# A change to a kernel

A Trainium2 kernel in raw Bass. Each change is traced through the code before it is run; then its result is given, and at the end why.

## The kernel

This version passes the check below. Parts that the changes do not touch are left out, as marked.

~~~python
from contextlib import ExitStack
import numpy as np
import concourse.bass as bass
from concourse import mybir
F32 = mybir.dt.float32
F32R = mybir.dt.float32r
I32 = mybir.dt.int32
U8 = mybir.dt.uint8
BF16 = mybir.dt.bfloat16
ALU = mybir.AluOpType
ACT = mybir.ActivationFunctionType
AX = mybir.AxisListType.X
P = 128
NB = 8
S = 512
NT = 4
D = 256
H = 16
DH = 64
NN = NB * NT
EPS = 1e-5
# ... lines 22 to 24 left out
E8, M = 8, 128
NS_E = 2 * NN + E8
# ... lines 27 to 32 stand in the diff
    matmul = transpose = activation = tensor_tensor = tensor_scalar = tensor_copy = tensor_reduce = op
    tensor_tensor_reduce = scalar_tensor_tensor = reciprocal = bn_stats = bn_aggr = memset = affine_select = op
    dma_start = indirect_dma_start = then_inc = drain = op
# ... lines 36 to 41 left out
        self.idle, self.over, self.count, self.landed = {True: [], False: []}, set(), {}, []
# ... lines 43 to 52 left out
    def did(self, name, *key):
        step = 16 if name[:2] in ("d_", "i_") else 1
        if not self.real:
            if name not in self.sem:
                self.begin(name)
            assert name not in self.over, name
            i = self.sem[name][0]
            self.count[i] += step
            assert key not in self.value[name], (name, key)
            self.value[name][key] = self.count[i]
        return self.sem[name][1], step
# ... lines 64 to 73 left out
    def wait_ge(self, *conds):
        if not self.c.real:
            return
        want = {}
        flat = list(conds)
        while flat:
            x = flat.pop(0)
            if isinstance(x, list):
                flat = x + flat
            elif x is not None:
                i, sem = self.c.sem[x[0]]
                v = self.c.value[x[0]][x[1:]]
                if v > max(self.seen.get(i, 0), want.get(i, (0, 0))[0]):
                    want[i] = (v, sem)
        for i, (v, sem) in want.items():
            self.e.wait_ge(sem, v)
            self.seen[i] = v
class Cell:
    def __init__(self, ap, *over):
        self.ap, self.over = ap, list(over)
class Use:
    def __init__(self, i, cell):
        self.i, self.ap, self.room = i, cell.ap, cell.over
class Ring:
    def __init__(self, cells):
        self.cells = [c if isinstance(c, Cell) else Cell(c) for c in cells]
        self.n, self.taken = 0, {}
    def take(self, key, *over):
        if key not in self.taken:
            i = self.n % len(self.cells)
            self.n += 1
            self.taken[key] = Use(i, self.cells[i])
            self.cells[i].over = list(over)
        return self.taken[key]
    def of(self, key):
        return self.taken[key] if key in self.taken else Use(0, self.cells[0])
class Arena:
    def __init__(self, nc, start, end):
        self.nc, self.start, self.pos, self.end = nc, start, start, end
    def __call__(self, name, shape, dt=F32):
        size = int(np.prod(shape[1:])) * mybir.dt.size(dt)
        at = (self.pos + 31) // 32 * 32
        self.pos = at + size
        assert self.pos <= self.end, (name, self.pos, self.end)
        return self.nc.alloc_sbuf_tensor_at(name, list(shape), dt, offset=at)
# ... lines 119 to 127 left out
def at(name, *key):
    return (name, *key)
# ... lines 130 to 154 left out
def cols(t):
    return t[tuple(slice(None) for _ in t.shape)]
# ... lines 157 to 204 left out
def last_heads():
# ... lines 206 to 208 left out
    one = list(weave((head_middle(b, 0), 11), (head_middle(b, 1), 11), (head_front(b, 2), 2))) + list(head_front(b, 3))
    two = list(weave((head_middle(b, 2), 11), (head_middle(b, 3), 11), (head_back(b, 0), 3), (head_back(b, 1), 3)))
    return start, one, two, list(weave((head_back(b, 2), 3), (head_back(b, 3), 3)))
CLEARS = 32
def order_one():
    out = [("ln_x", 0), ("norm_x", 0), ("fold_key",), ("turn_x", 0, 0), ("turn_x", 0, 1), ("keys", 0), ("vals", 0),
           ("fold_value",), ("queries", 0, 0)]
    half = H // 2
    last = NB * half
    def step(m):
# ... lines 219 to 222 left out
        turn = lambda *lots: [("turn_p", o[0], 2 * o[1] + j, lot) for j, lot in lots] if old else []
# ... lines 224 to 230 left out
        end = done and d[1] == half - 1
# ... lines 232 to 260 left out
    sb, top = Arena(nc, k.base, k.split), Arena(nc, k.split, k.hi)
# ... lines 262 to 310 left out
    k.ob.cells[0].over = [at("nvwo_mm", 0)]
    k.zt = top("zt", [P, D])
# ... lines 313 to 316 left out
        cell.over = [at("wn1", 0), at("wn1", 1)]
    for step, *key in k.order1 + k.tail1:
        if step in ("hs", "hv"):
# ... lines 320 to 327 left out
def ln_tiles(sb, tag, n):
    return [dict(st=sb(f"{tag}st{i}", [P, NT, 6]), mv=sb(f"{tag}mv{i}", [P, NT, 2]),
                 ve=sb(f"{tag}ve{i}", [P, NT]), rs=sb(f"{tag}rs{i}", [P, NT])) for i in range(n)]
def sync_one(k, sp, w):
    ins, did = k.ins, k.c.did
# ... lines 333 to 359 left out
def sync_one_steps(k, sp, w, order):
    ins, did = k.ins, k.c.did
    xv = ins["x"].rearrange("b (t p) d -> b p t d", p=P)
    for step, *key in order:
        if step == "keys":
            b = key[0]
            if b + 1 < NB:
                w.wait_ge(at("turn_x", b, 0), at("turn_x", b, 1))
                sp.dma_start(cols(k.xin), xv[b + 1]).then_inc(*did("d_xin", b + 1))
            m8 = k.mrow.of(b)
            w.wait_ge(m8.room)
            sp.dma_start(m8.ap[:, :], ins["mask"][b:b + 1, :].bitcast(U8).broadcast_to([P, S])).then_inc(*did(f"d_mrow{b % 2}", b))
        elif step == "x_last":
            for t in range(NT):
                sp.dma_start(x1_tile(k, NB - 1, t), ins["x"][NB - 1, t * P:(t + 1) * P, :]).then_inc(*did("d_xl", t))
        elif step == "turn_o" and key[0] < NB - 1:
# ... lines 376 to 378 left out
            sp.dma_start(x.ap[:, :], ins["x"][b, t * P:(t + 1) * P, :]).then_inc(*did(f"d_xr{t % 2}", b, t))
        elif step == "x1":
            b, t = key
            w.wait_ge(at("x1", b, t))
            sp.dma_start(k.x1d[b * NT + t], x1_tile(k, b, t)).then_inc(*did(f"d_x1_{t % 2}", b, t))
def tensor_one(k, pe, w, order):
    did, ident = k.c.did, k.ident
# ... lines 386 to 443 left out
                          start=False, stop=True, tile_position=(DH * j, 0)).then_inc(*did("S", b, p, t, j))
# ... lines 445 to 540 left out
    did = k.c.did
# ... lines 542 to 591 left out
                dv.tensor_tensor_reduce(pb.ap[:, j, SEG[t]:SEG[t] + n], rS.of(("S", b, p, t, j)).ap[:, 0:n],
                                        k.bias[:, h, CAUSAL[t]:CAUSAL[t + 1]], -1.0, sn.ap[:, t, h:h + 1], ALU.add, ALU.min,
                                        ms.ap[:, 0, j, t:t + 1]).then_inc(*did("ttr", b, p, t, j))
# ... lines 595 to 626 left out
                dv.tensor_scalar(k.hn[:, 2 * u + j, :], k.acc[u][:, j * D:(j + 1) * D], n["mv"][:, j, 0:1], n["rs"][:, j:j + 1],
                                 ALU.subtract, ALU.mult).then_inc(*did("norm_o", b, 2 * u + j))
# ... lines 629 to 633 left out
        elif step in ("hs", "hv"):
# ... lines 635 to 666 left out
def ln_stats(k, dv, w, tag, key, n, srcs):
    did = k.c.did
    for i, s in enumerate(srcs):
        dv.bn_stats(n["st"][:, i, :], s).then_inc(*did(tag + "_st", *key, i))
    for i in range(len(srcs)):
        w.wait_ge(at(tag + "_st", *key, i))
        dv.bn_aggr(n["mv"][:, i, :], n["st"][:, i, :]).then_inc(*did(tag + "_ag", *key, i))
    w.wait_ge(at(tag + "_ag", *key, len(srcs) - 1))
    dv.tensor_scalar(n["ve"][:, 0:len(srcs)], n["mv"][:, 0:len(srcs), 1], EPS, None, ALU.add).then_inc(*did(tag + "_ve", *key))
# ... lines 676 to 686 left out
        one, two = q3[:, 4 * u:4 * u + 4, :].unsqueeze(2).broadcast_to([P, 4, H, 16]), k3.unsqueeze(1).broadcast_to([P, 4, H, 16])
# ... lines 688 to 691 left out
        one, two = s3[:, 4 * u:4 * u + 4, :].unsqueeze(2).broadcast_to([P, 4, 16, H]), v3.unsqueeze(1).broadcast_to([P, 4, 16, H])
# ... lines 693 to 711 left out
    did = k.c.did
# ... lines 713 to 813 left out
    did = k.c.did
# ... lines 815 to 825 left out
            po.tensor_tensor(n["rs"][:, 0:NT], n["ve"][:, 0:NT], k.mhalf[:, 0:NT], ALU.pow).then_inc(*did("lnx_rs", *key))
            w.wait_ge(at("minus", 0))
            po.tensor_tensor(k.nmr[:, :], n["mv"][:, :, 0], k.minus[:, :], ALU.mult).then_inc(*did("lnx_ne", *key))
            w.wait_ge(at("lnx_rs", *key), at("lnx_ne", *key))
            po.tensor_tensor(k.nmr[:, :], k.nmr[:, :], n["rs"][:, 0:NT], ALU.mult).then_inc(*did("lnx_nm", *key))
# ... lines 831 to 833 left out
            po.tensor_tensor(n["rs"][:, 0:2], n["ve"][:, 0:2], k.mhalf[:, 0:2], ALU.pow).then_inc(*did("lno_rs", *key))
        elif step == "clear" and key[0] == 0:
            po.memset(k.zt[:, :], 0.0).then_inc(*did("zero", 0))
        elif step in ("hs", "hv"):
# ... lines 838 to 851 left out
GT = GB * NT
LOT = ((0, 3 * NT), (3 * NT, NN - NT), (NN - NT, NN))
# ... lines 854 to 858 left out
SENT = (1, 1, 2, 1, 2, 2, 1, 2, 0, 2, 1)
def order_tail():
    start, one, two, end = last_heads()
    turns = [("r_init",)] + [(x, b) for b in range(NB - 1) for x in ("r_turn", "r_score", "r_back")]
    rows = [[("scatter", n) for n in range(*lots)] for lots in LOT]
    early = rows[0] + rows[1]
# ... lines 865 to 875 left out
    for n, part in enumerate(two):
# ... lines 877 to 881 left out
        early = early[SENT[n]:]
    out += chain
    for part in end:
        out += part + [next(share)] + early[:2]
        early = early[2:]
    out += early
    b = NB - 1
    out += [("r_turn", b), ("r_score", b), ("r_back", b)] + routes(LAST)[:-1] + [next(share), ("count", LAST)]
# ... lines 890 to 896 stand in the diff
    k.exc, k.inc = [None] * len(LOT), [None] * len(LOT)
    k.order2 = order_two(share)
    k.yd = nc.dram_tensor("y_scratch", [NN, P, D], F32).ap()
    k.yed = nc.dram_tensor("ye_scratch", [NS_E * P, D], F32).ap()
    k.wt = sb("ew_wt", [P, 2, E8])
    k.wg = sb("ew_wg", [DH, E8])
# ... lines 903 to 908 stand in the diff
    k.upper = sb("ew_upper", [P, P])
    k.thr = sb("ew_thr", [P, 2 * NN])
    k.iota = sb("ew_iota", [P, NS_E])
# ... lines 912 to 924 left out
    k.tot = sb("e_tot", [P, 4, E8])
# ... lines 926 to 936 left out
    k.kk = Ring([low(f"e_kk{i}", [P, 2, 2, M]) for i in range(3)])
    k.aS = Ring([low(f"e_aS{i}", [P, 2, P]) for i in range(3)])
    k.eys = Ring([low(f"e_ys{i}", [P, 2, D]) for i in range(3)])
    k.bank = [Cell(k.ps[:, i, :]) for i in range(8)]
# ... lines 941 to 945 left out
    at_ = Arena(nc, k.base, k.base + 17 * 1024)
# ... lines 947 to 953 left out
    k.mb1 = at_("mw_b1", [P, D])
    k.mx = at_("m_x", [P, NT, D])
# ... lines 956 to 960 left out
def sync_two(k, sp, w, order):
    did, ins = k.c.did, k.ins
    def load(name, i, dst, src):
        sp.dma_start(dst, src).then_inc(*did("d_" + name, i))
    for step, *key in order:
        if step == "e_weights":
# ... lines 967 to 974 left out
            load("shared", 1, cols(k.su), ins["sh_up"].rearrange("(c p) m -> p c m", p=P))
            load("shared", 2, cols(k.sd), ins["sh_down"].rearrange("(c p) m -> p c m", p=P))
            load("tables", 0, cols(k.upper), ins["c_upper"])
# ... lines 978 to 983 stand in the diff
            load("mw", 7, cols(k.mwv), ins["wi_v"].rearrange("(c p) n -> p c n", p=P))
            load("mw", 1, cols(k.mbqk), ins["bi_qk"])
            load("mw", 2, cols(k.mbv), row(ins["bi"][2 * D:3 * D]))
# ... lines 987 to 992 left out
        elif step == "e_load":
            for x in range(E8):
                g4 = k.gu[:, x, :].rearrange("p (c k m) -> p c k m", c=2, k=2)
                sp.dma_start(g4[:, :, 0, :], ins["moe_gate"][x].rearrange("(c p) m -> p c m", p=P)).then_inc(*did("d_gu", 2 * x))
                sp.dma_start(g4[:, :, 1, :], ins["moe_up"][x].rearrange("(c p) m -> p c m", p=P)).then_inc(*did("d_gu", 2 * x + 1))
                sp.dma_start(k.dn[:, x, :], ins["moe_down"][x]).then_inc(*did("d_dn", x))
        elif step == "shared":
            i = key[0]
            if i >= 3 and i % 2 == 1:
# ... lines 1002 to 1007 stand in the diff
                y = k.eys.of(j - 3)
                w.wait_ge(at("e_yc", j - 3))
                sp.dma_start(k.yed[pairs_of(j - 3), :].rearrange("(u p) d -> p u d", p=P), y.ap[:, :, :]).then_inc(*did(f"d_eys{(j - 3) % 3}", j - 3))
def tensor_two(k, pe, w, order):
    did, ident = k.c.did, k.ident
# ... lines 1013 to 1119 left out
def vector_two(k, dv, w, order):
    did = k.c.did
    for step, *key in order:
# ... lines 1123 to 1129 left out
        elif step in ("r_soft", "r_rank", "r_cnt", "r_oh"):
# ... lines 1131 to 1153 left out
        elif step == "count":
# ... lines 1155 to 1160 stand in the diff
            i = key[0] - 1
# ... lines 1162 to 1182 left out
def wide8(t, n):
    return t.unsqueeze(1).broadcast_to([P, n, E8])
def count(k, dv, w, g):
    did = k.c.did
    n0, n1 = LOT[g]
# ... lines 1188 to 1199 left out
    inc, exc, row = c[a], c[1 - a], c[2]
# ... lines 1201 to 1223 left out
def slots(k, dv, w):
    did = k.c.did
    n = 2 * NN
    tot, nt, first, base = [k.tot[:, i, :] for i in range(4)]
# ... lines 1228 to 1240 left out
    te, own, at_ = [k.tev[:, i, :] for i in range(3)]
# ... lines 1242 to 1260 left out
    did = k.c.did
    n0, n1 = LOT[g]
    n, row = 2 * (n1 - n0), k.cum[g][2]
# ... lines 1264 to 1272 left out
def route(k, dv, w, step, g):
    did = k.c.did
    n0, n1 = LOT[g]
    GT = n1 - n0
# ... lines 1277 to 1293 left out
        own = lv.unsqueeze(3).broadcast_to([P, GT, E8, E8])
# ... lines 1295 to 1300 left out
        prior = k.before[:, :, :].unsqueeze(1).broadcast_to([P, GT, E8, E8])
# ... lines 1302 to 1312 left out
    did = k.c.did
# ... lines 1314 to 1363 left out
    did = k.c.did
# ... lines 1365 to 1384 left out
G4 = 4
# ... lines 1386 to 1391 left out
def period(b):
# ... lines 1393 to 1430 left out
    if b == NB - 3:
        load = [x for e in range(E8) for x in (("g_w1", e), ("g_w2", e))] + [("g_b1",)]
# ... lines 1433 to 1456 left out
def order_three():
    first = lambda b: [x for part in fetch_steps(b).values() for x in part]
# ... lines 1459 to 1465 left out
def setup_three(k, nc, ins):
    sb = Arena(nc, k.end2, k.hi)
# ... lines 1468 to 1471 left out
    at_y = (sb.pos + 31) // 32 * 32
    k.yT = sb("m_yT", [P, 2, S])
    k.myg = Ring([sb(f"m_yg{i}", [P, D]) for i in range(4)])
    at_q = sb.pos
    k.q2 = Ring([sb(f"m_q{i}", [P, S]) for i in range(12)])
    at_k = sb.pos
    k.k2 = Ring([sb(f"m_k{i}", [P, S]) for i in range(12)])
    for i in range(12):
        k.k2.cells[i].over = [at("m_k0", i)]
    at_v = sb.pos
    k.va = Ring([sb(f"m_va{i}", [P, NT, H, 32]) for i in range(3)])
    for i in range(3):
        k.va.cells[i].over = [at("m_va1", i)]
    k.mmx = Ring([sb(f"m_mx{i}", [P, NT, P]) for i in range(3)])
    for i in range(3):
        k.mmx.cells[i].over = [at("m_mx0", i)]
    at_p = sb.pos
    k.pt = Ring([sb(f"m_pt{i}", [P, G4, S]) for i in range(2)])
    k.of = sb("m_of", [P, S])
# ... lines 1491 to 1495 left out
    end = (sb.pos + 31) // 32 * 32
# ... lines 1497 to 1499 left out
    done = [at("m_exp", NB - 1, G4 - 1, NT - 1, j) for j in range(2)]
# ... lines 1501 to 1510 stand in the diff
    return dict(st=n["st"][:, t:t + 1, :], mv=n["mv"][:, t:t + 1, :], ve=n["ve"][:, t:t + 1], rs=n["rs"][:, t:t + 1])
# ... lines 1512 to 1514 left out
    did, ins = k.c.did, k.ins
# ... lines 1516 to 1548 left out
def tensor_three(k, pe, w, order):
    did, ident = k.c.did, k.ident
    for step, *key in order:
# ... lines 1552 to 1575 left out
        elif step == "m_max":
            b, g, t, half = key
            ring, q, kk = score_ring(k, b), k.q2.of((b, g)), k.k2.of((b, g))
# ... lines 1579 to 1653 left out
def vector_three(k, dv, w, order):
    did = k.c.did
    for step, *key in order:
# ... lines 1657 to 1670 left out
                dv.scalar_tensor_tensor(k.mx[:, t, :], y.ap[:, :], k.egate[:, n:n + 1], k.mx[:, t, :], ALU.mult, ALU.add).then_inc(*did("m_ga", b, t, u))
# ... lines 1672 to 1709 left out
        elif step == "f_norm":
            b, t = key
            z, n = k.zb[t].of((b, t)), tile_norm(k, t)
# ... lines 1713 to 1719 stand in the diff
def scalar_three(k, ac, w, order):
    did, ins = k.c.did, k.ins
    for step, *key in order:
        if step == "m_init":
            w.wait_ge(at("d_mw", 6))
            for i in range(12):
                ac.activation(k.k2.cells[i].ap[:, :], k.mbqk[:, G4 + 1:G4 + 2].broadcast_to([P, S]), ACT.Copy).then_inc(*did("m_k0", i))
# ... lines 1727 to 1732 left out
        elif step == "p_qk":
# ... lines 1734 to 1736 left out
            ac.activation(u.ap[:, :], one_bank(prep_ring(k, b).of(("qk", b, g)).ap), ACT.Identity, bias=k.mbq[:, g:g + 1],
                          scale=k.mbqk[:, G4:G4 + 1]).then_inc(*did("m_qkc", b, g))
# ... lines 1739 to 1754 left out
def gpsimd_three(k, po, w, order):
    did = k.c.did
    for step, *key in order:
# ... lines 1758 to 1774 left out
        elif step == "f_out":
# ... lines 1776 to 1778 left out
            po.tensor_tensor(n["rs"][:, 0:1], n["ve"][:, 0:1], k.mhalf[:, 0:1], ALU.pow).then_inc(*did("lnm_rs", b, t))
        elif step == "f_norm" and key[0] < NB - 1:
            b, t = key
            z = k.zb[t].of((b, t))
            w.wait_ge(at("m_xn", b, t))
# ... lines 1784 to 1815 stand in the diff
    k.cw = e["mx"]("h_cw", [P, NN, E8])
    k.hoh = e["mx"]("h_oh", [P, NN, E8])
# ... lines 1818 to 1831 stand in the diff
    k.hupper = e["end"]("hw_upper", [P, P])
    k.hthr = e["end"]("hw_thr", [P, NN])
# ... lines 1834 to 1858 stand in the diff
        sp.dma_start(dst, src).then_inc(*did("d_" + name, i))
    for step, *key in order:
        if step == "h_tables":
# ... lines 1862 to 1867 left out
            load("htab", 0, cols(k.hbefore), ins["c_before"])
            load("htab", 1, cols(k.hupper), ins["c_upper"])
            load("htab", 2, cols(k.hthr), ins["c_thr"][:, 0:NN])
# ... lines 1871 to 1900 stand in the diff
        if step == "h_turn":
            b = key[0]
            for c in range(2):
                m = k.hA.take(("turn", b, c), at("h_xT", b, c))
                w.wait_ge(at(f"d_hx2{b}", 0) if b < NB - 2 else at("m_lb" if b < NB - 1 else "m_lv", b, NT - 1), m.room)
# ... lines 1906 to 1908 left out
        elif step == "h_score":
            b = key[0]
# ... lines 1911 to 1917 stand in the diff
            l = k.hlgT.of(b)
            g = hlot(b)
            if b * NT == HLOT[g][0]:
# ... lines 1921 to 1927 left out
        elif step == "h_count":
# ... lines 1929 to 1932 left out
            w.wait_ge(at("h_oh", g), at("d_htab", 4), at("h_ones", 0), m.room)
            pe.matmul(m.ap[:, 0:n], k.hupper[:, :], flat, start=True, stop=True).then_inc(*did("hc_mm", g, 0))
            pe.matmul(m.ap[:, 256:256 + n], k.hones[:, :], flat, start=True, stop=True).then_inc(*did("hc_mm", g, 1))
        elif step == "h_expert":
            j = key[0]
# ... lines 1938 to 1946 stand in the diff
            if 0 <= j - 1 < NS_H:
# ... lines 1948 to 1956 left out
            if 0 <= j - 3 < NS_H:
# ... lines 1958 to 1963 left out
                i.then_inc(*did("h_o", n))
            if 0 <= j - 2 < NS_H:
                n = j - 2
                q, m = k.hhb.of(n), k.hT4.take(("e", n), at("h_relu", n))
                w.wait_ge(at("h_hb", n), m.room)
# ... lines 1969 to 1981 stand in the diff
        if step == "h_tables":
# ... lines 1983 to 1985 left out
        elif step == "h_count":
# ... lines 1987 to 1994 stand in the diff
                n = j - 1
                w.wait_ge(at("h_tei", 0))
                k.hreg_v[n] = dv.value_load(k.htei[0:1, n:n + 1], min_val=0, max_val=E8 - 1)
                q = k.hhb.take(n, at("h_hT_t", n))
                w.wait_ge(at("h_h", n), at("d_hw", E8, 0), q.room)
# ... lines 2000 to 2036 stand in the diff
# ... lines 2037 to 2044 left out
    inc, exc, row_ = c[a], c[1 - a], c[2]
# ... lines 2046 to 2065 left out
    dv.tensor_copy(k.hsposi[:, n0:n1], k.hspos[:, n0:n1]).then_inc(*did("hc_pos", g))
    k.exch[g], k.inch[g] = exc, inc
def hslots(k, dv, w):
    did = k.c.did
    tot, nt, first, base = [k.htot[:, i, :] for i in range(HLAST, HLAST + 4)]
    n = HLOT[HLAST][1] - HLOT[HLAST][0]
    w.wait_ge(at("hc_more", HLAST))
    dv.tensor_tensor(tot, k.htot[:, HLAST - 1, :], k.inch[HLAST][:, n - 1, :], ALU.add).then_inc(*did("hs_tot", 0))
    w.wait_ge(at("hs_tot", 0))
    dv.tensor_tensor(k.hmore[:, :, :], tot.unsqueeze(2).broadcast_to([P, E8, NN]),
                     k.hthr[:, :].unsqueeze(1).broadcast_to([P, E8, NN]), ALU.is_gt).then_inc(*did("hs_tot", 1))
    w.wait_ge(at("hs_tot", 1))
    dv.tensor_reduce(nt, k.hmore[:, :, :], AX, ALU.add).then_inc(*did("hs_tot", 2))
    w.wait_ge(at("hs_tot", 2))
    dv.tensor_tensor(k.hmore[:, :, 0:E8], k.hbefore[:, :, :], wide8(nt, E8), ALU.mult).then_inc(*did("hs_tot", 3))
# ... lines 2081 to 2118 stand in the diff
    G, X, n = 4, 2, n1 - n0
    l, s_, wv = k.hlg[:, n0:n1, :], k.hsm[:, :, n0:n1, :], k.cw[:, n0:n1, :]
# ... lines 2121 to 2125 left out
    w.wait_ge(at("m_AV", NB - 2, G4 - 1, NT - 1), at("m_mT", NB - 1, G4 - 1))
# ... lines 2127 to 2168 left out
    dv.tensor_tensor(pairs[:, :, :, 1], quad(7), pairs[:, :, :, 0], ALU.subtract).then_inc(*did("hg_out", g))
def scalar_four(k, ac, w, order):
    did, ins = k.c.did, k.ins
    for step, *key in order:
        if step == "h_turn":
            b = key[0]
            xt = k.hxT.take(b, at("h_lg", b))
# ... lines 2176 to 2182 stand in the diff
            w.wait_ge(at("h_lg", b), at("m_mT", NB - 1, G4 - 1), l.room)
            ac.activation(l.ap[:, :], k.hA.of(("score", b)).ap[0:12, :], ACT.Identity, bias=k.bgx[:, 0:1]).then_inc(*did("h_lgT", b))
# ... lines 2185 to 2189 left out
        elif step == "h_expert":
            j = key[0]
            if j < NS_H:
                t = k.hsT.take(j, at("h_h", j))
                w.wait_ge(at("h_sT_t", j), t.room)
                ac.activation(t.ap[:, :, :], k.hX.of(("e", j)).ap[:, 0:D].rearrange("p (c k) -> p c k", c=2), ACT.Copy).then_inc(*did("h_sT", j))
            if 0 <= j - 2 < NS_H:
                n = j - 2
# ... lines 2198 to 2237 stand in the diff
        self.nc, self.ins, self.out = nc, ins, out
        self.c = Counts(nc, ctx)
        self.fence = ctx.enter_context(nc.semaphore("fence"))
# ... lines 2241 to 2246 stand in the diff
        self.ident = sb("ident", [P, P])
        self.mhalf = sb("mhalf", [P, NT])
        self.epos = sb("e_pos2", [P, 2 * NN], I32)
        self.egate = sb("e_gate2", [P, 2 * NN])
        self.base = sb.pos
        self.ereg, self.hreg, self.hreg_v = {}, {}, {}
# ... lines 2253 to 2256 left out
def row(v):
    return v.rearrange("(o n) -> o n", o=1).broadcast_to([P, v.shape[0]])
# ... lines 2259 to 2355 left out
    before = np.tril(np.ones((8, 8), np.float32), -1)
# ... lines 2357 to 2373 left out
    rows = np.stack([np.where(place < 16, 0.25, 1.0), place == 16], 1).astype(np.float32)
# ... lines 2375 to 2401 left out
    ins = {k: nc.dram_tensor("in_" + k, v.shape, mybir.dt.from_np(v.dtype), kind="ExternalInput").ap()
           for k, v in arrays.items()}
    out = nc.dram_tensor("out_y", (NB, S, D), F32, kind="ExternalOutput").ap()
# ... lines 2405 to 2407 left out
~~~

## The check

Each version is built for the chip and then run in the instruction-level simulator with its race detector on. The run must end, and the outputs must be finite and agree with the reference within bounds. A version can fail by a data race, a semaphore race, a deadlock, NaN or inf, wrong values, a read of memory that it has not written, or a refusal by the build. The simulator fills memory that was never written with NaN and refuses most reads of bytes that still belong to an earlier tile. The race detector takes semaphore waits and drains, with what follows from them, as order. Queue order serves between TensorE's matmuls and transposes, except in the row-tile case below; on another engine it does not order a compute instruction's write after an earlier compute instruction's read, whatever the distance. It also counts as data races, when nothing orders them, two engines on one PSUM bank and 32-partition quadrant, reads included; two matmuls from different row tiles of one tiling mode into one bank and quadrant; and two Pool instructions in which different Q7 cores both read or both write the same 16 partitions, the cores being counted from each operand's start partition. A wait on an engine's compute instruction covers its earlier compute instructions. Most reads of SBUF or PSUM bytes last written under another tensor's name are refused, padding included.

## Change 1, to the kernel above

~~~diff
--- before.py
+++ after.py
@@ -27,6 +27,7 @@
 CAP = NN * P
 F = 512
 NS_H = NN + E8 - 1
+ROW = D + 2
 class Dry:
     def op(self, *a, **k):
         return self
@@ -890,7 +891,8 @@
     return out + rows[LAST] + [("slots",)], list(share)
 def order_two(share):
     out = [("mha_load",)] + share + [("expert", j) for j in range(4)] + [(x, g) for x in ("gate", "places") for g in range(len(LOT))]
-    return out + [("expert", j) for j in range(4, NS_E // 2 + 3)]
+    return out + [x for j in range(4, NS_E // 2 + 3) for x in
+                  ([("expert", j)] + ([("keep", j // 3 - 2)] if j % 3 == 0 and 0 <= j // 3 - 2 < NB else []))]
 def setup_two(k, nc, ins):
     sb, low = Arena(nc, k.split, k.hi), Arena(nc, k.base + 17 * 1024, k.split)
     k.tail, share = order_tail()
@@ -903,6 +905,7 @@
     k.cT = sb("ew_cT", [DH, NB])
     k.before = sb("ew_before", [P, E8, E8])
     k.ex1 = sb("e_x1", [P, NN, D])
+    k.ec2 = sb("ew_c2", [P, D])
     k.sg = sb("ew_sg", [P, 2, 2 * M])
     k.su = sb("ew_su", [P, 2, 2 * M])
     k.sd = sb("ew_sd", [P, 2, D])
@@ -978,6 +981,7 @@
             load("tables", 1, cols(k.thr), ins["c_thr"][:, 0:2 * NN])
             load("tables", 2, cols(k.iota), ins["c_iota"][:, 0:NS_E])
             load("tables", 3, cols(k.place), ins["c_place"])
+            load("ec2", 0, cols(k.ec2), row(ins["ln2_b"]))
         elif step == "mha_load":
             w.wait_ge(at("x1", NB - 1, NT - 1))
             load("mw", 0, cols(k.mwqk), ins["wi_qk"].rearrange("(c p) n -> p c n", p=P))
@@ -1002,6 +1006,10 @@
                 b = (i - 3) // 2
                 w.wait_ge(at("sh_y", b, 1))
                 sp.dma_start(k.yd[b * NT:(b + 1) * NT].rearrange("t p d -> p t d"), cols(k.yb.of(b).ap)).then_inc(*did(f"d_yd{b % 2}", b))
+        elif step == "keep":
+            b = key[0]
+            w.wait_ge(at("e_keep", b))
+            load("x1c", b, k.x1c[b * NT:(b + 1) * NT].rearrange("t p d -> p t d"), k.ex1[:, b * NT:(b + 1) * NT, :])
         elif step == "expert":
             j = key[0]
             if 0 <= j - 3 < NS_E // 2:
@@ -1155,6 +1163,11 @@
             count(k, dv, w, key[0])
         elif step == "slots":
             slots(k, dv, w)
+        elif step == "keep":
+            b = key[0]
+            x = k.ex1[:, b * NT:(b + 1) * NT, :]
+            w.wait_ge(at("i_sc", NN - 1, 1), at("d_ec2", 0))
+            dv.tensor_tensor(x, x, k.ec2[:, :].unsqueeze(1).broadcast_to([P, NT, D]), ALU.add).then_inc(*did("e_keep", b))
         elif step == "places":
             places(k, dv, w, key[0])
         elif step == "shared":
@@ -1501,10 +1514,15 @@
     k.qF = Ring([Cell(k.ps[:, 4, :], done), Cell(k.ps[:, 5, :], done), Cell(k.ps[:, 7, :], at("m_of", NB - 1, G4 - 1)), k.qM.cells[0]])
     four = 4 * S * 4
     area = lambda at, n: Arena(nc, at, at + n)
-    k.x2a = [area(at_q + 2 * four, four), area(at_k, four), area(at_q, four), area(at_k + 2 * four, four)]
-    k.early = dict(y=area(at_y, four), v2=area(at_v + 2 * four, four), mx=area(at_v + 3 * four, 3 * NT * P * 4),
-                   v0=area(at_v, four), end=Arena(nc, end, k.hi))
-    k.spare = [area(at_q + four, four), area(at_k + four, four), area(at_v + four, four), Arena(nc, at_p, end),
+    y, q, kk = area(at_y, 2 * four), area(at_q + 2 * four, 2 * four), area(at_k + 2 * four, four + 64)
+    late = area(at_q + four, four)
+    k.hxT = Ring([[y(f"h_xT0{c}", [P, S]) for c in range(2)], [q(f"h_xT10", [P, S]), None]])
+    k.x2b = [q(f"h_x2_{b}", [P, NT, ROW]) for b in range(3)] + [y(f"h_x2_{b}", [P, NT, ROW]) for b in (3, 4)]
+    k.x2b += [kk(f"h_x2_{b}", [P, NT, ROW]) for b in (5, 6)] + [late("h_x2_7", [P, NT, ROW])]
+    k.hxT.cells[1].ap[1] = y("h_xT11", [P, S])
+    k.early = dict(q=q, v2=area(at_v + 2 * four, four), mx=area(at_v + 3 * four, 3 * NT * P * 4),
+                   v0=area(at_v + 64, four - 64), end=Arena(nc, end, k.hi))
+    k.spare = [late, area(at_k + four, four), area(at_v + four, four), Arena(nc, at_p, end),
                Arena(nc, k.base, k.end2), k.early["end"]]
 def tile_norm(k, t):
     n = k.lnm[0]
@@ -1713,7 +1731,7 @@
             if b == NB - 1:
                 dv.scalar_tensor_tensor(z.ap[:, :], z.ap[:, :], n["mv"][:, 0, 0:1], k.mg1[:, :], ALU.subtract, ALU.mult).then_inc(*did("m_xn", b, t))
                 w.wait_ge(at("lnm_rs", b, t), at("m_xn", b, t))
-                dv.scalar_tensor_tensor(k.x2b[b][:, t, :], z.ap[:, :], n["rs"][:, 0:1], k.mb1[:, :], ALU.mult, ALU.add).then_inc(*did("m_lv", b, t))
+                dv.scalar_tensor_tensor(k.x2b[b][:, t, 0:D], z.ap[:, :], n["rs"][:, 0:1], k.mb1[:, :], ALU.mult, ALU.add).then_inc(*did("m_lv", b, t))
                 continue
             w.wait_ge(at("lnm_rs", b, t))
             dv.tensor_scalar(z.ap[:, :], z.ap[:, :], n["mv"][:, 0, 0:1], n["rs"][:, 0:1], ALU.subtract, ALU.mult).then_inc(*did("m_xn", b, t))
@@ -1784,32 +1802,21 @@
             po.tensor_tensor(z.ap[:, :], z.ap[:, :], k.mg1[:, :], ALU.mult).then_inc(*did("m_lg", b, t))
             w.wait_ge(at("m_lg", b, t))
             if b >= NB - 2:
-                w.wait_ge([at("m_ST", NB - 3, G4 - 1, NT - 1, i) for i in range(2)])
-            out = z.ap[:, :] if b < NB - 2 else k.x2b[b][:, t, :]
+                w.wait_ge([at("m_ST", NB - 3, G4 - 1, NT - 1, i) for i in range(2)], at("m_AV", NB - 2, G4 - 1, NT - 1))
+            out = z.ap[:, :] if b < NB - 2 else k.x2b[b][:, t, 0:D]
             po.tensor_tensor(out, z.ap[:, :], k.mb1[:, :], ALU.add).then_inc(*did("m_lb", b, t))
 HLOT = ((0, NN - 2 * NT), (NN - 2 * NT, NN - NT), (NN - NT, NN))
 HLAST = len(HLOT) - 1
+HX, HZ, HG = 10, 6, 4
 def hlot(b):
     return max(0, b - (NB - 3))
 def count_ring(k, g):
     return k.hX if g == 1 else k.hA
 def order_four():
-    out = [("h_more",)] + [("h_expert", j) for j in range(4)] + [("h_places", g) for g in range(len(HLOT))]
-    out += [("h_expert", j) for j in range(4, NS_H + 3)]
-    out += [("h_collect", n) for n in range(NT)]
-    for b in range(NB):
-        out += [("h_sum", n) for n in range(b * NT, (b + 1) * NT)]
-        if b + 1 < NB:
-            out += [("h_collect", n) for n in range((b + 1) * NT, (b + 2) * NT)]
-        out.append(("h_norm", b))
-    return out
+    return [("h_more",)] + [("h_expert", j) for j in range(NS_H + 6)] + [("h_end",)]
 def setup_four(k, nc, ins):
     k.order4 = order_four()
-    k.ysd = nc.dram_tensor("ys_scratch", [NS_H * P, D], F32).ap()
-    two = [[a(f"h_x2_{2 * i + j}", [P, NT, D]) for j in range(2)] for i, a in enumerate(k.x2a)]
-    k.x2b = [x for x2 in two for x in x2]
     e, sb = k.early, Spaces(*k.spare)
-    k.hxT = Ring([e["y"](f"h_xT{i}", [P, 2, S]) for i in range(2)])
     k.hsm = e["v2"]("h_sm", [P, 13, NN, 4])
     k.hlg = e["v2"]("h_lg", [P, NN, 12])
     k.hlgT = Ring([e["mx"](f"h_lgT{i}", [12, S]) for i in range(2)])
@@ -1818,14 +1825,13 @@
     k.hcum = [[e["v0"](f"h_cum{g}{i}", [P, n1 - n0, E8]) for i in range(3)] for g, (n0, n1) in enumerate(HLOT)]
     k.hmore = e["v0"]("h_more", [P, E8, NN])
     k.hin = e["v0"]("h_in", [P, NS_H, E8])
+    k.hin2 = e["q"]("h_in2", [P, NS_H, E8])
     k.htot = e["v0"]("h_tot", [P, HLAST + 4, E8])
-    k.hte = e["v0"]("h_te", [P, 3, NS_H])
+    k.hte = e["v0"]("h_te", [P, 5, NS_H])
     k.hgix = e["v0"]("h_gix", [P, NS_H], I32)
     k.htei = e["v0"]("h_tei", [P, NS_H], I32)
     k.hspos = e["v0"]("h_spos", [P, NN])
     k.hsposi = e["v0"]("h_sposi", [P, NN], I32)
-    k.hposi = e["v0"]("h_posi", [P, NN], I32)
-    k.gsum = e["v0"]("h_gsum", [P, NN])
     k.wgx = e["end"]("hw_gx", [P, 2, 12])
     k.bgx = e["end"]("hw_bgx", [12, 1])
     k.hbefore = e["end"]("hw_before", [P, E8, E8])
@@ -1834,25 +1840,21 @@
     k.hiota = e["end"]("hw_iota", [P, NS_H])
     k.hplace = e["end"]("hw_place", [P, E8 + 1])
     k.hones = e["end"]("h_ones", [P, P])
-    k.hxr = sb("h_xr", [P, NN, D])
     k.b2 = sb("hw_b2", [P, E8 * D])
     k.g2 = sb("hw_g2", [P, D])
-    k.c2 = sb("hw_c2", [P, D])
     k.hsT = Ring([sb(f"h_sT{i}", [P, 2, P]) for i in range(3)])
-    k.hxs = Ring([sb(f"h_xs{i}", [P, D]) for i in range(4)])
+    k.hxs = Ring([sb(f"h_xs{i}", [P, ROW]) for i in range(HX)])
     k.hhb = Ring([sb(f"h_hb{i}", [P, F]) for i in range(2)])
     k.hhT = Ring([sb(f"h_hT{i}", [P, 4, P]) for i in range(2)])
-    k.hys = Ring([sb(f"h_ys{i}", [P, D]) for i in range(3)])
-    k.lnh = ln_tiles(sb, "h_ln", 2)
+    k.hz = Ring([sb(f"h_z{i}", [P, D]) for i in range(HZ)])
+    k.hxg = Ring([sb(f"h_xg{i}", [P, D]) for i in range(HG)])
+    k.lnh = ln_tiles(sb, "h_ln", 3)
     bank = [Cell(k.ps[:, i, :], at("m_max", NB - 1, G4 - 1, NT - 1, 1) if i < 4 else None) for i in range(8)]
     for i in (2, 3):
         bank[i].over = [at("m_exp", NB - 1, G4 - 1, NT - 1, j) for j in range(2)]
     k.hA, k.hB = Ring(bank[0:1]), Ring(bank[1:2])
     k.hX, k.hH, k.hT4, k.hD = [Ring(bank[i:i + 2]) for i in (0, 2, 4, 6)]
-    k.hZ = Ring(bank)
     k.exch, k.inch = [None] * len(HLOT), [None] * len(HLOT)
-    k.hyg = Ring([sb(f"h_yg{i}", [P, D]) for i in range(8)])
-    k.hdg = Ring([sb(f"h_dg{i}", [P, P]) for i in range(8)])
 def sync_four(k, sp, w, order):
     did, ins = k.c.did, k.ins
     def load(name, i, dst, src):
@@ -1871,30 +1873,16 @@
             load("htab", 3, cols(k.hiota), ins["c_iota"][:, 0:NS_H])
             load("htab", 4, cols(k.hplace), ins["c_place"])
         elif step == "h_load":
-            w.wait_ge([at("m_ST", NB - 2, G4 - 1, NT - 1, i) for i in range(2)])
+            w.wait_ge([at("m_ST", NB - 2, G4 - 1, NT - 1, i) for i in range(2)], at("m_AV", NB - 2, G4 - 1, NT - 1))
+            w.wait_ge(at("m_v", NB - 1, 1), at("m_ga", NB - 1, NT - 1, 1))
             for b in range(NB - 2):
                 w.wait_ge([at(f"d_x2_{t}", b, t) for t in range(NT)])
-                load(f"hx2{b}", 0, cols(k.x2b[b]), k.x2d[b * NT:(b + 1) * NT].rearrange("t p d -> p t d"))
+                load(f"hx2{b}", 0, k.x2b[b][:, :, 0:D], k.x2d[b * NT:(b + 1) * NT].rearrange("t p d -> p t d"))
         elif step == "h_more":
             load("b2", 0, cols(k.b2), row(ins["b2"].rearrange("x d -> (x d)")))
             load("g2", 0, cols(k.g2), row(ins["ln2_g"]))
-            load("c2", 0, cols(k.c2), row(ins["ln2_b"]))
-        elif step == "h_expert":
-            j = key[0]
-            if j % NT == 1 and j // NT < NB:
-                b = j // NT
-                w.wait_ge(at("h_sT_t", j - 1))
-                load(f"hxr{b}", 0, k.hxr[:, b * NT:(b + 1) * NT, :], k.x1d[b * NT:(b + 1) * NT].rearrange("t p d -> p t d"))
-            if 0 <= j - 3 < NS_H:
-                n = j - 3
-                w.wait_ge(at("h_yb", n))
-                sp.dma_start(k.ysd[n * P:(n + 1) * P, :], k.hys.of(n).ap[:, :]).then_inc(*did(f"d_hys{n % 3}", n))
-        elif step == "h_norm":
-            b = key[0]
-            w.wait_ge(at("h_res", b, NT - 1))
-            sp.dma_start(k.out[b].rearrange("(t p) d -> p t d", p=P), k.hxr[:, b * NT:(b + 1) * NT, :]).then_inc(*did("d_out", b))
-            if b == NB - 1:
-                w.wait_ge(at("d_out", b))
+        elif step == "h_end":
+            w.wait_ge([at(f"i_out{n % HZ}", n) for n in range(NS_H - HZ, NS_H)])
 def tensor_four(k, pe, w, order):
     did, ident = k.c.did, k.ident
     for step, *key in order:
@@ -1911,7 +1899,7 @@
             m, xt = k.hA.take(("score", b), at("h_lgT", b)), k.hxT.of(b)
             w.wait_ge(at("h_xT", b, 1), at("d_gx", 8), at("d_bg", 0), at("d_bx", 0), m.room)
             for c in range(2):
-                i = pe.matmul(m.ap[0:12, :], k.wgx[:, c, :], xt.ap[:, c, :], start=(c == 0), stop=(c == 1))
+                i = pe.matmul(m.ap[0:12, :], k.wgx[:, c, :], xt.ap[c][:, :], start=(c == 0), stop=(c == 1))
             i.then_inc(*did("h_lg", b))
         elif step == "h_back":
             b = key[0]
@@ -1938,9 +1926,9 @@
             if j < NS_H:
                 if j == 0:
                     for n in range(NS_H):
-                        k.hxs.take(n, at("h_sT_t", n))
+                        k.hxs.take(n, at("h_sT_t", n), at("h_z", n), at(f"i_hxg{n % HG}", n), at(f"i_out{n % HZ}", n))
                 x, m = k.hxs.of(j), k.hX.take(("e", j), at("h_sT", j))
-                w.wait_ge(at(f"i_hxs{j % 4}", j), m.room)
+                w.wait_ge(at(f"i_hxs{j % HX}", j), m.room)
                 for c in range(2):
                     i = pe.transpose(m.ap[:, c * P:(c + 1) * P], x.ap[:, c * P:(c + 1) * P], ident[:, :])
                 i.then_inc(*did("h_sT_t", j))
@@ -1969,13 +1957,6 @@
                 for f in range(4):
                     i = pe.transpose(m.ap[:, f * P:(f + 1) * P], q.ap[:, f * P:(f + 1) * P], ident[:, :])
                 i.then_inc(*did("h_hT_t", n))
-        elif step == "h_sum":
-            n = key[0]
-            m, y, g = k.hZ.take(n, at("h_cen", n)), k.hyg.of(n), k.hdg.of(n)
-            w.wait_ge(m.room)
-            pe.matmul(m.ap[:, 0:D], ident[:, :], k.x2b[n // NT][:, n % NT, :], start=True, stop=False)
-            w.wait_ge(at(f"i_hyg{n % 8}", n), at("h_dg", n))
-            pe.matmul(m.ap[:, 0:D], g.ap[:, :], y.ap[:, :], start=False, stop=True).then_inc(*did("h_z", n))
 def vector_four(k, dv, w, order):
     did = k.c.did
     for step, *key in order:
@@ -1987,8 +1968,6 @@
             hcount(k, dv, w, key[0])
         elif step == "h_slots":
             hslots(k, dv, w)
-        elif step == "h_places":
-            hplaces(k, dv, w, key[0])
         elif step == "h_expert":
             j = key[0]
             if 0 <= j - 1 < NS_H:
@@ -2000,37 +1979,40 @@
                 dv.tensor_tensor(q.ap[:, :], k.hH.of(("e", n)).ap, k.b1[:, bass.ds(k.hreg_v[n] * F, F)], ALU.add).then_inc(*did("h_hb", n))
             if 0 <= j - 3 < NS_H:
                 n = j - 3
-                y = k.hys.take(n, at(f"d_hys{n % 3}", n))
-                w.wait_ge(at("h_o", n), at("d_b2", 0), y.room)
-                dv.tensor_tensor(y.ap[:, :], k.hD.of(("e", n)).ap[:, 0:D], k.b2[:, bass.ds(k.hreg_v[n] * D, D)], ALU.add).then_inc(*did("h_yb", n))
-            if 0 <= j - 6 < NN:
-                n = j - 6
-                w.wait_ge(at(f"d_hxr{n // NT}", 0), at("d_c2", 0))
-                dv.tensor_tensor(k.hxr[:, n, :], k.hxr[:, n, :], k.c2[:, :], ALU.add).then_inc(*did("h_xrb", n))
-        elif step == "h_norm":
-            b = key[0]
-            ns, n = range(b * NT, (b + 1) * NT), k.lnh[b % 2]
-            w.wait_ge([at("h_z", i) for i in ns])
-            if b >= 2:
-                w.wait_ge(at("h_res", b - 2, NT - 1))
-            ln_stats(k, dv, w, "lnh", key, n, [k.hZ.of(i).ap[:, 0:D] for i in ns])
-            w.wait_ge(at("d_g2", 0), at("i_hsc", NN - 1))
-            for i, z in enumerate(ns):
-                dv.scalar_tensor_tensor(k.x2b[b][:, i, :], k.hZ.of(z).ap[:, 0:D], n["mv"][:, i, 0:1], k.g2[:, :],
-                                        ALU.subtract, ALU.mult).then_inc(*did("h_cen", z))
-            w.wait_ge(at("lnh_rs", b), at("h_xrb", NN - 1))
-            for i, z in enumerate(ns):
-                w.wait_ge(at("h_cen", z))
-                dv.scalar_tensor_tensor(k.hxr[:, z, :], k.x2b[b][:, i, :], n["rs"][:, i:i + 1], k.hxr[:, z, :],
-                                        ALU.mult, ALU.add).then_inc(*did("h_res", b, i))
+                i, l, x = n % 2, k.lnh[n // 2 % 3], k.hxs.of(n).ap
+                z = k.hz.take(n, at(f"i_out{n % HZ}", n))
+                w.wait_ge(at("h_o", n), at("d_b2", 0), z.room)
+                dv.tensor_tensor(z.ap[:, :], k.hD.of(("e", n)).ap[:, 0:D], k.b2[:, bass.ds(k.hreg_v[n] * D, D)], ALU.add).then_inc(*did("h_yb", n))
+                w.wait_ge(at("h_yb", n), at(f"i_hxs{n % HX}", n))
+                dv.scalar_tensor_tensor(z.ap[:, :], z.ap[:, :], x[:, D:D + 1], x[:, 0:D], ALU.mult, ALU.add).then_inc(*did("h_z", n))
+                w.wait_ge(at("h_z", n))
+                dv.bn_stats(l["st"][:, i, :], z.ap[:, :]).then_inc(*did("h_st", n))
+                w.wait_ge(at("h_st", n))
+                dv.bn_aggr(l["mv"][:, i, :], l["st"][:, i, :]).then_inc(*did("h_ag", n))
+                w.wait_ge(at("h_ag", n), at("d_g2", 0))
+                if last_of_two(n):
+                    dv.tensor_scalar(l["ve"][:, 0:i + 1], l["mv"][:, 0:i + 1, 1], EPS, None, ALU.add).then_inc(*did("h_ve", n // 2))
+                dv.scalar_tensor_tensor(z.ap[:, :], z.ap[:, :], l["mv"][:, i, 0:1], k.g2[:, :], ALU.subtract, ALU.mult).then_inc(*did("h_cen", n))
+            for n in ended(j):
+                z, l = k.hz.of(n), k.lnh[n // 2 % 3]
+                w.wait_ge(at("h_cen", n), at("h_rs", n // 2), at(f"i_hxg{n % HG}", n))
+                dv.scalar_tensor_tensor(z.ap[:, :], z.ap[:, :], l["rs"][:, n % 2:n % 2 + 1], k.hxg.of(n).ap[:, :], ALU.mult, ALU.add).then_inc(*did("h_res", n))
+def last_of_two(n):
+    return n % 2 == 1 or n == NS_H - 1
+def ended(j):
+    p = (j - 5) // 2
+    return [n for n in (2 * p, 2 * p + 1) if n < NS_H] if j >= 5 and j % 2 == 1 else []
 def hcount(k, dv, w, g):
     did = k.c.did
     n0, n1 = HLOT[g]
     n = n1 - n0
     cw, oh = k.cw[:, n0:n1, :], k.hoh[:, n0:n1, :]
-    w.wait_ge(at("hg_out", g))
+    w.wait_ge(at("hg_out", g), at("d_htab", 4))
     dv.tensor_scalar(oh, cw, 0.0, None, ALU.is_gt).then_inc(*did("h_oh", g))
-    dv.tensor_reduce(k.gsum[:, n0:n1], cw, AX, ALU.add).then_inc(*did("h_gs", g))
+    for b in range(n0 // NT, n1 // NT):
+        dv.tensor_reduce(k.x2b[b][:, :, D:D + 1].rearrange("p t o -> p (t o)"), k.cw[:, b * NT:(b + 1) * NT, :], AX, ALU.add).then_inc(*did("h_gs", b))
+        dv.tensor_scalar(k.x2b[b][:, :, D + 1:D + 2].rearrange("p t o -> p (t o)").bitcast(I32), k.hiota[:, b * NT:(b + 1) * NT],
+                         float(P), k.hplace[:, E8:E8 + 1], ALU.mult, ALU.add).then_inc(*did("h_id", b))
     mr, mt = [count_ring(k, g).of(("count", g)).ap[:, i:i + n * E8].rearrange("p (t x) -> p t x", x=E8) for i in (0, 256)]
     w.wait_ge(at("hc_mm", g, 1))
     c = k.hcum[g]
@@ -2081,38 +2063,33 @@
     w.wait_ge(at("hs_tot", 3))
     dv.tensor_reduce(first, k.hmore[:, :, 0:E8], AX, ALU.add).then_inc(*did("hs_first", 0))
     w.wait_ge(at("hs_first", 0))
-    dv.tensor_scalar(base, first, 128.0, None, ALU.mult).then_inc(*did("hs_base", 0))
-    te, own, at_ = [k.hte[:, i, :] for i in range(3)]
-    dv.tensor_tensor(k.hin[:, :, :], k.hiota[:, :].unsqueeze(2).broadcast_to([P, NS_H, E8]), wide8(first, NS_H),
+    te, own, at_, end, slot = [k.hte[:, i, :] for i in range(5)]
+    dv.tensor_scalar(base[:, 0:1], nt[:, E8 - 1:E8], first[:, E8 - 1:E8], 1.0, ALU.add, ALU.subtract).then_inc(*did("hs_base", 0))
+    dv.scalar_tensor_tensor(tot, tot, 1.0, k.hplace[:, 0:E8], ALU.subtract, ALU.add).then_inc(*did("hs_tot", 4))
+    w.wait_ge(at("hs_base", 0))
+    dv.tensor_scalar(slot, k.hiota[:, :], base[:, 0:1], None, ALU.min).then_inc(*did("hs_slot", 0))
+    w.wait_ge(at("hs_slot", 0))
+    dv.tensor_tensor(k.hin[:, :, :], slot.unsqueeze(2).broadcast_to([P, NS_H, E8]), wide8(first, NS_H),
                      ALU.is_ge).then_inc(*did("hs_in", 0))
-    w.wait_ge(at("hs_in", 0))
+    w.wait_ge(at("hs_in", 0), at("hs_tot", 4))
     dv.tensor_reduce(te, k.hin[:, :, :], AX, ALU.add).then_inc(*did("hs_te", 0))
+    dv.tensor_tensor(k.hin2[:, :, :], k.hin[:, :, :], wide8(tot, NS_H), ALU.mult).then_inc(*did("hs_in2", 0))
     w.wait_ge(at("hs_te", 0))
     dv.tensor_tensor(k.hin[:, :, :], k.hin[:, :, :], wide8(first, NS_H), ALU.mult).then_inc(*did("hs_in", 1))
     dv.tensor_scalar(te, te, 1.0, None, ALU.subtract).then_inc(*did("hs_te", 1))
+    w.wait_ge(at("hs_in2", 0))
+    dv.tensor_reduce(end, k.hin2[:, :, :], AX, ALU.max).then_inc(*did("hs_end", 0))
     w.wait_ge(at("hs_in", 1))
     dv.tensor_reduce(own, k.hin[:, :, :], AX, ALU.max).then_inc(*did("hs_own", 0))
     w.wait_ge(at("hs_own", 0), at("hs_te", 1))
-    dv.tensor_tensor(at_, k.hiota[:, :], own, ALU.subtract).then_inc(*did("hs_own", 1))
+    dv.tensor_tensor(at_, slot, own, ALU.subtract).then_inc(*did("hs_own", 1))
     dv.tensor_copy(k.htei[:, :], te).then_inc(*did("h_tei", 0))
     w.wait_ge(at("hs_own", 1))
-    dv.tensor_scalar(at_, at_, float(NN - 1), float(P), ALU.min, ALU.mult).then_inc(*did("hs_own", 2))
+    dv.tensor_scalar(at_, at_, float(P), k.hplace[:, E8:E8 + 1], ALU.mult, ALU.add).then_inc(*did("hs_own", 2))
     w.wait_ge(at("hs_own", 2))
     dv.scalar_tensor_tensor(own, te, float(CAP), at_, ALU.mult, ALU.add).then_inc(*did("hs_own", 3))
-    w.wait_ge(at("hs_own", 3))
-    dv.tensor_scalar(k.hgix[:, :], own, k.hplace[:, E8:E8 + 1], None, ALU.add).then_inc(*did("hgix", 0))
-def hplaces(k, dv, w, g):
-    did = k.c.did
-    n0, n1 = HLOT[g]
-    n, row_ = n1 - n0, k.hcum[g][2]
-    w.wait_ge(at("hs_base", 0))
-    dv.tensor_tensor(row_[:, :, :], k.exch[g][:, :, :], wide8(k.htot[:, HLAST + 3, :], n), ALU.add).then_inc(*did("hp_row", g, 0))
-    w.wait_ge(at("hp_row", g, 0))
-    dv.tensor_tensor(row_[:, :, :], row_[:, :, :], k.hoh[:, n0:n1, :], ALU.mult).then_inc(*did("hp_row", g, 1))
-    w.wait_ge(at("hp_row", g, 1))
-    dv.tensor_reduce(k.hspos[:, n0:n1], row_[:, :, :], AX, ALU.add).then_inc(*did("hp_row", g, 2))
-    w.wait_ge(at("hp_row", g, 2))
-    dv.tensor_copy(k.hposi[:, n0:n1], k.hspos[:, n0:n1]).then_inc(*did("h_posi", g))
+    w.wait_ge(at("hs_own", 3), at("hs_end", 0))
+    dv.tensor_tensor(k.hgix[:, :], own, end, ALU.min).then_inc(*did("hgix", 0))
 def gating(k, dv, w, g):
     did = k.c.did
     n0, n1 = HLOT[g]
@@ -2176,7 +2153,7 @@
             w.wait_ge(at("m_v", NB - 1, 1), [at("m_ga", NB - 1, NT - 1, 1)])
             for c in range(2):
                 w.wait_ge(at("h_tr", b, c), xt.room)
-                ac.activation(xt.ap[:, c, :], k.hA.of(("turn", b, c)).ap, ACT.Copy).then_inc(*did("h_xT", b, c))
+                ac.activation(xt.ap[c][:, :], k.hA.of(("turn", b, c)).ap, ACT.Copy).then_inc(*did("h_xT", b, c))
         elif step == "h_score":
             b = key[0]
             l = k.hlgT.take(b, at("h_lgb", b))
@@ -2198,40 +2175,41 @@
                 t = k.hhT.take(n, at("h_o", n))
                 w.wait_ge(at("h_hT_t", n), t.room)
                 ac.activation(t.ap[:, :, :], k.hT4.of(("e", n)).ap.rearrange("p (f k) -> p f k", f=4), ACT.Relu).then_inc(*did("h_relu", n))
-        elif step == "h_collect":
-            n = key[0]
-            g = k.hdg.take(n, at("h_z", n))
-            w.wait_ge(at("h_gs", HLAST), g.room)
-            ac.activation(g.ap[:, :], k.ident[:, :], ACT.Copy, scale=k.gsum[:, n:n + 1]).then_inc(*did("h_dg", n))
 def gpsimd_four(k, po, w, order):
     did = k.c.did
     for step, *key in order:
         if step == "h_scatter":
             n = key[0]
-            w.wait_ge(at("hc_pos", hlot(n // NT)))
-            po.indirect_dma_start(k.xed, bass.IndirectOffsetOnAxis(ap=k.hsposi[:, n:n + 1], axis=0), k.x2b[n // NT][:, n % NT, :],
+            w.wait_ge(at("h_gs", n // NT), at("h_id", n // NT), at("hc_pos", hlot(n // NT)))
+            po.indirect_dma_start(k.xhd, bass.IndirectOffsetOnAxis(ap=k.hsposi[:, n:n + 1], axis=0), k.x2b[n // NT][:, n % NT, :],
                                   None).then_inc(*did("i_hsc", n))
         elif step == "h_expert":
             j = key[0]
             def fetch(n):
                 x = k.hxs.of(n)
                 w.wait_ge(at("hgix", 0), at("i_hsc", NN - 1), x.room)
-                po.indirect_dma_start(x.ap[:, :], None, k.xed, bass.IndirectOffsetOnAxis(ap=k.hgix[:, n:n + 1], axis=0)).then_inc(*did(f"i_hxs{n % 4}", n))
+                po.indirect_dma_start(x.ap[:, :], None, k.xhd, bass.IndirectOffsetOnAxis(ap=k.hgix[:, n:n + 1], axis=0)).then_inc(*did(f"i_hxs{n % HX}", n))
             if j == 0:
                 for n in range(3):
                     fetch(n)
+            if 0 <= j - 6 < NS_H:
+                n = j - 6
+                w.wait_ge(at("h_res", n))
+                po.indirect_dma_start(k.out.rearrange("b s d -> (b s) d"), bass.IndirectOffsetOnAxis(ap=k.hxs.of(n).ap[:, D + 1:D + 2].bitcast(I32), axis=0),
+                                      k.hz.of(n).ap[:, :], None).then_inc(*did(f"i_out{n % HZ}", n))
             if j + 3 < NS_H:
                 fetch(j + 3)
-        elif step == "h_collect":
-            n = key[0]
-            y = k.hyg.take(n, at("h_z", n))
-            w.wait_ge([at(f"d_hys{i % 3}", i) for i in range(NS_H - 3, NS_H)], at("h_posi", HLAST), y.room)
-            po.indirect_dma_start(y.ap[:, :], None, k.ysd, bass.IndirectOffsetOnAxis(ap=k.hposi[:, n:n + 1], axis=0)).then_inc(*did(f"i_hyg{n % 8}", n))
-        elif step == "h_norm":
-            b = key[0]
-            n = k.lnh[b % 2]
-            w.wait_ge(at("lnh_ve", b))
-            po.tensor_tensor(n["rs"][:, 0:NT], n["ve"][:, 0:NT], k.mhalf[:, 0:NT], ALU.pow).then_inc(*did("lnh_rs", b))
+            if 0 <= j - 1 < NS_H:
+                n = j - 1
+                x, r = k.hxs.of(n), k.hxg.take(n, at("h_res", n))
+                w.wait_ge(at(f"i_hxs{n % HX}", n), r.room)
+                po.indirect_dma_start(r.ap[:, :], None, k.x1c.rearrange("t p d -> (t p) d"),
+                                      bass.IndirectOffsetOnAxis(ap=x.ap[:, D + 1:D + 2].bitcast(I32), axis=0)).then_inc(*did(f"i_hxg{n % HG}", n))
+            if 0 <= j - 3 < NS_H and last_of_two(j - 3):
+                p, l = (j - 3) // 2, k.lnh[(j - 3) // 2 % 3]
+                c = (j - 3) % 2 + 1
+                w.wait_ge(at("h_ve", p), at("mhalf", 0))
+                po.tensor_tensor(l["rs"][:, 0:c], l["ve"][:, 0:c], k.mhalf[:, 0:c], ALU.pow).then_inc(*did("h_rs", p))
 ONE = frozenset("x_last turn_h lat q2 kv2 hs hs_soft hs_sum hv hv_end turn_o x1".split())
 class Kernel:
     def __init__(self, nc, ctx, ins, out):
@@ -2241,6 +2219,8 @@
         self.ps = ctx.enter_context(nc.psum_tensor("ps", [P, 8, 512], F32))
         self.x1d = nc.dram_tensor("x1_scratch", [NN, P, D], F32).ap()
         self.x2d = nc.dram_tensor("x2_scratch", [NN, P, D], F32).ap()
+        self.x1c = nc.dram_tensor("x1c_scratch", [NN, P, D], F32).ap()
+        self.xhd = nc.dram_tensor("xh_scratch", [E8 * CAP, ROW], F32).ap()
         self.xed = nc.dram_tensor("xe_scratch", [E8 * CAP, D], F32).ap()
         self.lo, self.hi = nc.sbuf_base, nc.sbuf_usable_end
         sb = Arena(nc, self.lo, self.hi)
~~~

### Trace

1. The hunks in order.
   - `ROW = D + 2` = 258 is added.
   - Phase 2 gains `keep` steps, a tile `k.ec2` with load `d_ec2`, a Vector add into `k.ex1` (`e_keep`), and a store to new DRAM `k.x1c` (`d_x1c`).
   - Phase 3 setup moves `h_xT*` and `h_x2_*` into areas over `yT`, `myg`, `q2`, `k2` and 64 bytes of `va`. `m_lv` and `m_lb` write columns 0:D.
   - Phase 4 drops `h_collect`, `h_sum`, `h_norm`, `h_places`, `ysd`, `hxr`, `hyg`, `hdg`, `gsum`. It gains rings `hxs` (10), `hz` (6), `hxg` (4), and `lnh` with 3 entries.
   - `hcount` writes two extra columns of `x2b`. `hslots` gains `slot`, `end`, `hin2`.
   - The output leaves by indirect scatters `i_out`. DRAM `x1c` and `xhd` are declared.

2. `keep`: `j` from 4 to 38 with `j % 3 == 0` gives j=6→b=0, j=9→b=1, j=27→b=7, so all eight batches. Vector adds in place after `at("i_sc", NN - 1, 1), at("d_ec2", 0)`, so the scatters out of `k.ex1` have landed. The store waits `e_keep`. No printed line waits on `d_x1c` before the phase 4 gather from `k.x1c`. The code at the phase boundaries (the fence, the `landed` list) is left out, so this remains an open point.

3. Layout: S=512 makes a cell 2048 bytes and `four` 8192. An `h_x2` tile is 4·258·4 = 4128 bytes, which is 129·32.
   - `y`: 2·2048 + 2·4128 + 2048 = 14400 of 16384.
   - `q`: 2048 + 3·4128 = 14432, plus `hin2` 39·8·4 = 1248, gives 15680 of 16384.
   - `kk`: 8256 of 8256.
   - `kk` reaches 64 bytes into `va` cell 0, and `v0` starts at `at_v + 64`, so those two do not overlap.

   All fit.

4. Are the old tenants gone? `x2b[0..4]` lie over `q2` cells 8-11, `k2` cells 0-3, `myg` and `q2` cells 0-1. Batch 6 uses q/k cells 0-3, and `h_load` waits `m_ST` of NB-2. `myg` is covered by `at("m_ga", NB - 1, NT - 1, 1)`. `va` cell 0 serves batch 6, and `x2b[6]` is written by Pool only after the added `at("m_AV", NB - 2, G4 - 1, NT - 1)`. `x2b[7]` is on q cells 4-6 of batch 7 and is written from that batch's finished attention output, hence after its score matmuls.

5. Scatter into `xhd`: it reads all 258 columns. Columns 0:D are ordered through `hc_pos` (turn, score, gating and count all come first). Columns D and D+1 are covered by `h_gs` and `h_id`. The tables `hiota` and `hplace` are covered by `at("d_htab", 4)`, the fifth increment on that name.

6. `hslots`, traced on Vector in issue order after `first`:
   - `base[:, 0:1]` (`hs_base`) and the in-place `tot` (`hs_tot`, 4); wait `hs_base`; `slot`; wait `hs_slot`; `hin = slot >= first` (`hs_in`, 0).
   - wait `hs_in` 0 and `hs_tot` 4.
   - `dv.tensor_reduce(te, k.hin[:, :, :], ...)` increments `hs_te`, 0.
   - `dv.tensor_tensor(k.hin2[:, :, :], k.hin[:, :, :], wide8(tot, NS_H), ALU.mult)` increments `hs_in2`, 0.
   - `w.wait_ge(at("hs_te", 0))`.
   - `dv.tensor_tensor(k.hin[:, :, :], k.hin[:, :, :], wide8(first, NS_H), ALU.mult)` increments `hs_in`, 1.

7. Is the write of `hin` in the last line ordered after the read of `hin` by the `hin2` product? The wait between them is on `hs_te` 0, issued before the `hin2` product. A wait covers that instruction and its predecessors, so it covers the first reduction and not the product. The first wait that covers the product, `w.wait_ge(at("hs_in2", 0))`, stands two instructions after the overwrite. No drain stands between.
   Both are Vector instructions, and the check does not take Vector queue order as ordering a write after an earlier read. The bytes are the same 39·8 floats on all 128 partitions, under one name. The Trainium skill's VectorE page likewise says the per-instruction pipeline drain is a start gap and no visibility fence. This is an unordered write after read, and it occurs on every schedule, whatever the inputs. Before the change only the `te` reduction read `hin` there, and the `hs_te` wait covered it.

8. The ring in `h_expert`: Pool step j waits `h_ve` from Vector step j, or `h_res(j-5)`, made at Vector step j or j-1. Vector step j waits `h_rs` from Pool step j-1. `fetch(j + 3)` needs the release of slot j-7, whose `i_out` Pool issued at step j-1. `hz` needs `i_out(j-9)`, issued at Pool step j-3. No cycle appears. The last tile n=38 is alone in its pair: `c` = 1, `h_res` at j=43, scatter at j=44 of 0..44.

9. `lnh` reuse after three pairs: Vector's rewrite of `ve` follows its own wait on `h_rs` of the old pair. Pool's rewrite of `rs` follows its wait on `h_res` of the old pair. `mv` is covered by the waits on `h_cen` and `h_rs`. No race there.

10. Surplus slots: `slot = min(iota, last slot)` repeats the last tile whenever fewer than 39 tiles are needed. The repeated `i_out` scatters then write the same rows of `out` from different semaphores. Nothing orders n against n+1, since `z.room` reaches back only six tiles. The values are equal, but the DRAM writes are unordered. The Trainium skill's DMA page says only the completion semaphore orders two DMAs. Whether the detector sees indirect rows is not printed, so this is a possible second race, and it comes later in time.

11. Weighing: the `hin` overwrite in `hslots` comes before any phase 4 expert work, and its missing wait is certain from printed lines. The surplus-tile output writes are the same kind of fault, later and less certain. The values themselves look right, and no deadlock was found. The forecast is a data race reported between the `hin2` product and the in-place `hin` product.

Verdict before the run: it fails with a data race (chance of passing: 6 in 100).

### Result

The version failed with a data race.

~~~text
RaceCondition: Single-core race (core 0)
WRITE(out_y) without proper synchronization with prior op WRITE(out_y) that updates s123 to 112, but this WRITE only waited on s123 >= 96. Both are SDMA packets (numbered per (queue, engine) ring, over the whole run, in the order their producers registered them): prior is packet #346 on SWDGE queue 0 (qPoolDynamic) engine 0; current is packet #347 on SWDGE queue 0 (qPoolDynamic) engine 0: same ring (engine 0), but no packet from #346 up to (not including) #347 carries DMB or WB, and a bit on the later packet itself orders nothing before it. Remedy: DMB or WB on the earlier packet (or one betwe [cut]
Prior Instruction I-28496 :  PL DMACopy out=[dt.float32@out_y_set:[[256, 4096], [1, 256]]] in=[dt.float32@h_z0_334_set:[[256, 128], [1, 256]], dt.int32@h_xs6_326_set+257:[[258, 128], [1, 1]], R[Pool_last_index_28494]] queue=qPoolDynamic mode=Copy oob_is_err=True cce_op=AluOpType.bypass single_packet=False ant_dge_precooked=False  update:S[s123]+=16
Current Instruction I-28500 :  PL DMACopy out=[dt.float32@out_y_set:[[256, 4096], [1, 256]]] in=[dt.float32@h_z1_335_set:[[256, 128], [1, 256]], dt.int32@h_xs7_327_set+257:[[258, 128], [1, 1]], R[Pool_last_index_28498]] queue=qPoolDynamic mode=Copy oob_is_err=True cce_op=AluOpType.bypass single_packet=False ant_dge_precooked=False  update:S[s125]+=16
~~~

## Trying a fix

Step 10 found it: `I-28496` is tile 36, raising `s123` (`i_out0`) to 112; `I-28500` is tile 37, covered only to tile 30's 96. From tile `NN` on, each scatter must await its predecessor. Step 7's `hin` overwrite gets its missing wait too. The message's remedy is cut.

~~~diff
--- before.py
+++ after.py
@@ -2075,5 +2075,5 @@
     dv.tensor_reduce(te, k.hin[:, :, :], AX, ALU.add).then_inc(*did("hs_te", 0))
     dv.tensor_tensor(k.hin2[:, :, :], k.hin[:, :, :], wide8(tot, NS_H), ALU.mult).then_inc(*did("hs_in2", 0))
-    w.wait_ge(at("hs_te", 0))
+    w.wait_ge(at("hs_te", 0), at("hs_in2", 0))
     dv.tensor_tensor(k.hin[:, :, :], k.hin[:, :, :], wide8(first, NS_H), ALU.mult).then_inc(*did("hs_in", 1))
     dv.tensor_scalar(te, te, 1.0, None, ALU.subtract).then_inc(*did("hs_te", 1))
@@ -2195,5 +2195,5 @@
             if 0 <= j - 6 < NS_H:
                 n = j - 6
-                w.wait_ge(at("h_res", n))
+                w.wait_ge(at("h_res", n), at(f"i_out{(n - 1) % HZ}", n - 1) if n >= NN else None)
                 po.indirect_dma_start(k.out.rearrange("b s d -> (b s) d"), bass.IndirectOffsetOnAxis(ap=k.hxs.of(n).ap[:, D + 1:D + 2].bitcast(I32), axis=0),
                                       k.hz.of(n).ap[:, :], None).then_inc(*did(f"i_out{n % HZ}", n))
~~~

The tokens need at least 32 tiles, so only tiles 32 to 38 can repeat slot 31 or a later last slot. Each now waits for the full increment of its predecessor, issued one Pool step earlier, so the writes form a chain without a cycle. The `hs_in2` wait is on an earlier Vector instruction. No count or space changes. A fault hidden behind the first, in the last tiles or at the end, remains possible. Chance of passing: 85 in 100.

The patched version passed the check.

The run confirms that ordered scatters clear the reported race; nothing was run on a chip. It is a cure: waits start at tile `NN`, giving up overlap between neighbouring late scatters, distinct ones included. The `hs_in2` wait was never tested alone, so it is not proven. One repetition remains: `ALU.min` with `end` makes rows of a partly filled tile repeat inside one scatter, where no wait can go.

## Why change 1 failed

The rule comes from the message, and the Trainium skill's DMA page agrees: on one ring with no barrier between, a packet's write is not ordered after an earlier packet's write, and nothing is ordered across engines; a completion wait orders the two DMAs. Before the change no such pair existed: `h_norm` stored each batch to its own rows of `k.out`.

By the code repeated tiles use the same rows and expert, so they should write equal bytes in either order. Only the checker objects to this pair (not run on a chip).

The trace in hindsight. The verdict was right, but its main reason was not what the run reported. Step 11 forecast the race "between the `hin2` product and the in-place `hin` product" and called it "certain from printed lines". The message names two writes of `out_y`. The `hin` pair comes before the reported scatters and the failing run did not report it; the patched version orders both places.

Step 10 had the reported cause but ranked it second. Its doubt whether the detector sees indirect rows is likely settled: n=0 and n=1 were not reported.

Step 4 says "`q2` cells 0-1"; `h_x2_4` spans bytes 32 to 4160 of `q2`, touching cells 0-2. Its "`q2` cells 8-11" is also loose: `h_xT10` fills cell 8, and `x2b[0]` starts at cell 9. Step 2's `d_x1c` doubt rested on left-out lines and was not reported.

To carry over. When two DMAs can write the same rows, as where a clamped index makes surplus loop trips repeat a tile, look for a completion wait that orders the later one after the earlier. The check asks for it even if the values are equal.
